# A change to a kernel

A Trainium2 kernel in Tile for eight cores. Each change is traced through the code before it is run; then its result is given, and at the end why.

## The inputs

From the reference program:

~~~python
kernel_name = 'mk_conv_preact_d1_conv_nhwc128_r4_3df941'
_drawn_inputs = setup_float32
def setup_float32(seed: int=0):
    np.random.seed(seed)
    _w = jnp.asarray
    def _rec_inputs():
        import jax
        import jax.numpy as jnp
        _gk = jax.random.key(0)
        x = -0.0003957 + 1 * jax.random.normal(jax.random.fold_in(_gk, 1), (32, 56, 56, 32), jnp.float32)
        return x
    x = _rec_inputs()
    def _L0_conv_setup():
        import jax, jax.numpy as jnp
        import numpy as np
        M_FILTERS = 5
        key = jax.random.key(0)
        ks = jax.random.split(key, 5)
        X = jax.random.normal(ks[0], (32, 56, 56, 32), dtype=jnp.float32)
        W = jax.random.normal(ks[1], (3, 3, 32, 32), dtype=jnp.float32) * 0.1
        beta = jax.random.normal(ks[2], (3,), dtype=jnp.float32)
        v = jax.random.normal(ks[3], (3,), dtype=jnp.float32) * 0.1
        bias = jax.random.normal(ks[4], (3,), dtype=jnp.float32) * 0.1
        return {'X': X, 'W': W, 'beta': beta, 'v': v, 'bias': bias, 'stride': 1}
    _L0_conv_all = _L0_conv_setup()
    _L0_conv_in = {k: v for k, v in _L0_conv_all.items() if k in ('W', 'beta', 'v', 'bias')}
    del _L0_conv_all
    return {'x': x, 'L0_conv_W': _L0_conv_in['W'], 'L0_conv_beta': _L0_conv_in['beta'], 'L0_conv_v': _L0_conv_in['v'], 'L0_conv_bias': _L0_conv_in['bias']}
def setup_float32(seed=0):
    import zlib
    import numpy as np
    out = dict(_drawn_inputs(seed))
    spreads = {}
    factors = {'L0_conv_bias': 34.0}
    for name, (base, spread) in spreads.items():
        noise = np.random.default_rng([zlib.crc32(name.encode()), seed]).standard_normal(out[name].shape)
        drawn = base * np.exp(spread * noise) if base else spread * noise
        out[name] = jnp.asarray(drawn.astype(out[name].dtype))
    for name, factor in factors.items():
        out[name] = (out[name] * factor).astype(out[name].dtype)
    return out
def setup_inputs():
    return {k: jnp.asarray(v).astype(jnp.bfloat16) for k, v in setup_float32(0).items()}
~~~

## The kernel

This version passes the check below.

~~~python
import ml_dtypes
import numpy as np
from concourse import mybir
from concourse.libnrt import PhysicalAddress, get_dma_mask_from_physical, logical_to_physical_core_id
H = 56
C = 32
HW = 28 * C
NB = 7
RP = 112
SLOT = {-1: 0, 6: 1, 7: 8, **{j: j + 2 for j in range(6)}}
ORDER = (6, 0, 1, 2, 3, 4, 5)
NW = 9216.0
NPIX = float(H * H)
EPS = 1e-5 * NPIX / 4
def input_shard_spec():
    return {"x": (("core_a", "core_b", "hbm"), None, None, None)}
def _const_table():
    p = np.arange(128)
    dl = (p[:, None] % 32 == p[None, :] % 32).astype(np.float32)
    g = p // 32
    ident = (p[:, None] == np.arange(128)[None, :]).astype(np.float32)
    smul = np.array([-1.0, -0.5, 0.5, 1.0])[g][:, None]
    coefn = np.array([[-1, 0, 0, 0, 1], [1, -1, 0, 0, 0], [0, 0, 1, -1, 0], [0, 0, 0, 1, -1]])[g]
    coefs = np.array([[2, 0, 0, 0, 2], [-2, 2, 0, 0, 0], [0, 0, -2, 2, 0], [0, 0, 0, -2, 2]])[g]
    sel = np.array([[-1, 0, 0, 0, -1], [1, -1, 0, 0, 0], [0, 0, 1, -1, 0], [0, 0, 0, 1, -1]])[g] * 0.5
    rows = np.array([[0, 0.5, -0.5, 0, 0], [0, 1, -1, 0, 0], [0, -2, 2, 0, 0], [0, 0, 0, 0, 144],
                     [0, 0, 0, 0, -2]])
    rows = np.tile(rows.reshape(1, -1), (128, 1))
    t = np.concatenate([smul, coefn, coefs, sel, rows, ident, dl], 1).astype(np.float32)
    return t.astype(ml_dtypes.bfloat16)
def kernel(tc, ins, outs):
    nc = tc.nc
    bf, f32 = mybir.dt.bfloat16, mybir.dt.float32
    OP, AF, ET = mybir.AluOpType, mybir.ActivationFunctionType, mybir.EngineType
    x, out = ins["x"], outs[0]
    w = ins["L0_conv_W"]
    xi = x.rearrange("i h (s w) c -> i (h s) (w c)", s=2)
    ov = out.rearrange("(r i) h (s w) c -> i (h s) r (w c)", r=8, s=2)
    V, A, T, P = nc.vector, nc.scalar, nc.tensor, nc.gpsimd
    tab = _const_table()
    chunks = (((0, 3), (3, 7), (7, 11), (11, 15), (15, 19), (19, 23), (23, 28)),
              ((0, 7), (7, 11), (11, 15), (15, 19), (19, 23), (23, 28)),
              ((0, 7), (7, 11), (11, 15), (15, 23), (23, 28)), ((0, 7), (7, 15), (15, 23), (23, 28)))
    stores = (((0, 11), (11, 19), (19, 28)),) * 2 + (((0, 15), (15, 28)),) * 2
    with tc.sbuf_pool(name="cst", bufs=1) as cst, tc.sbuf_pool(name="wrk", bufs=2) as wrk, \
            tc.psum_pool(name="pp", bufs=1) as pp:
        def bank(k, shape, dt=f32, name="ps"):
            return pp.tile(shape, dt, name=name, tag=f"b{k}")
        def ctile(shape, dt, name):
            return cst.tile(shape, dt, name=name)
        xs = [ctile([128 if i == 0 else RP, HW], bf, f"x{i}") for i in range(4)]
        wc = ctile([128, 72], bf, "wc")
        wq = ctile([128, 3, 3, C], bf, "wq")
        wi = ctile([128, 3, 3, C], bf, "wi")
        ct = ctile([128, tab.shape[1]], bf, "ct")
        par = ctile([128, 3, 3], bf, "par")
        St = [ctile([128, NB + 2, 116], bf, f"St{i}") for i in range(4)]
        land = [ctile([RP, 8, HW], bf, f"land{i}") for i in range(4)]
        one1 = ctile([128, 1], f32, "one1")
        oneb = ctile([128, 1], bf, "oneb")
        epst = ctile([128, 1], f32, "epst")
        onw = ctile([128, 128], f32, "onw")
        zb = ctile([128, 512], bf, "zb")
        Wt = ctile([128, 3, 6, C], bf, "Wt")
        G = ctile([128, 128], f32, "G")
        NI = ctile([128, 128], bf, "NI")
        BD = ctile([128, 3, 128], bf, "BD")
        SMUL = ct[:, 0:1]
        CN, CS, SEL, SELC, CCN, CCS, KN, KW = (ct[:, 1 + 5 * k:6 + 5 * k] for k in range(8))
        I128 = ct[:, 41:169]
        ident = ct[:RP, 41:41 + RP]
        DL = ct[:, 169:297]
        wqf = wq[:].rearrange("p a b o -> p (a b o)")
        def manual():
            return tc.manual_schedule(engines={ET.PE, ET.DVE, ET.Activation, ET.Pool, ET.SP})
        def kp(i):
            return 128 if i == 0 else RP
        with manual():
            def load(i):
                nc.sync.dma_start(out=xs[i][:RP], in_=xi[i])
            tabd = nc.inline_tensor(tab, name="ctab")
            wif = wi[:].rearrange("p a b o -> p (a b o)").bitcast(f32)
            P.memset(wif[32:64], 0.0)
            P.memset(wif[64:128], 0.0)
            V.memset(xs[0][:].bitcast(f32), 0.0)
            V.memset(zb[:].bitcast(f32), 0.0)
            V.memset(one1[:], 1.0)
            A.activation(out=one1[:], in_=one1[:], func=AF.Sqrt)
            nc.sync.dma_start(out=wc[:], in_=w.rearrange("a b i o -> (a b i o)").rearrange("(p f) -> p f", p=128))
            nc.sync.dma_start(out=ct[:], in_=tabd[:])
            nc.sync.dma_start(out=wi[:32].rearrange("i a b o -> i (a b) o"), in_=w.rearrange("a b i o -> i (a b) o"))
            load(0)
            for k, n in ((1, "L0_conv_v"), (0, "L0_conv_beta"), (2, "L0_conv_bias")):
                nc.sync.dma_start(out=par[:, k], in_=ins[n][:].partition_broadcast(128))
            for i in range(1, 4):
                load(i)
            V.memset(onw[:], 1.0 / NW)
            V.memset(oneb[:], 1.0)
            V.memset(epst[:], 1e-5)
            P.memset(Wt[:], 0.0)
            for i, t in enumerate(St):
                P.memset(t[:, :, 0:2], 0.0)
                P.memset(t[:, :, 114:116], 0.0)
                P.memset(t[:, 0], 0.0)
                P.memset(t[:, 8], 0.0)
                if i == 0:
                    P.tensor_scalar(out=G[:], in0=DL, scalar1=1.0 / NPIX, scalar2=None, op0=OP.mult)
            hv = ctile([128, 3], f32, "hv")
            nbs, bbs = ctile([128, 1], f32, "nbs"), ctile([128, 1], f32, "bbs")
            bb = ctile([128, 2, 3], f32, "bb")
            warm = bank(0, [128, 512], name="warm")
            def spin(n, cols):
                for _ in range(n):
                    T.matmul(warm[:, :cols], zb[:, :128], zb[:, :cols], start=True, stop=True)
            wacc = ctile([128, 2], f32, "wacc")
            wscr = ctile([128, 2, 72], f32, "wscr")
            spin(15, 128)
            V.tensor_scalar(out=wscr[:, 0], in0=wc[:], scalar1=1.0, scalar2=0.0, op0=OP.mult, op1=OP.add,
                            accum_out=wacc[:, 0:1])
            A.activation(out=wscr[:, 1], in_=wc[:], func=AF.Square, accum_out=wacc[:, 1:2])
            pw0 = bank(1, [128, 2], name="pw0")
            T.matmul(pw0[:], onw[:], wacc[:], start=True, stop=True)
            def gram(i, b):
                g = bank(b, [128, 128], name="g")
                for j in range(NB):
                    blk = xs[i][:, j * 128:(j + 1) * 128]
                    T.matmul(g[:, :128], blk, blk, start=j == 0, stop=j == NB - 1)
                return g
            def sums(i, b):
                g = bank(b, [128, 1], name="gs")
                for j in range(NB):
                    T.matmul(g[:], xs[i][:, j * 128:(j + 1) * 128], oneb[:kp(i)], start=j == 0, stop=j == NB - 1)
                return g
            xT = [ctile([128, NB, RP], bf, f"xT{i}") for i in range(4)]
            sx = [ctile([128, 3], f32, f"sx{i}") for i in range(4)]
            mm = [ctile([128, 3], f32, f"m{i}") for i in range(4)]
            tn = [ctile([128, 3], f32, f"tn{i}") for i in range(4)]
            def turn(i, b, k0=0, k1=NB):
                pt = bank(b, [128, k1 - k0, RP], bf, name="pt")
                for k in range(k0, k1):
                    j = ORDER[k]
                    T.transpose(pt[:, k - k0], xs[i][:, j * 128:(j + 1) * 128], ct[:kp(i), 41:41 + RP])
                return pt
            def keep(i, pt):
                A.activation(out=xT[i][:].rearrange("p k r -> p (k r)"), in_=pt[:].rearrange("p k r -> p (k r)"),
                             func=AF.Copy, accum_out=sx[i][:, 0:1])
                if i > 1:
                    A.mul(out=sx[i][:, 2:3], in_=sx[i][:, 0:1], mul=-1.0)
            def diag(i, g):
                scr = wrk.tile([128, 128], bf, name="scr", tag="scr")
                V.scalar_tensor_tensor(out=scr[:], in0=g[:], scalar=EPS, in1=NI[:], op0=OP.add, op1=OP.mult,
                                       accum_out=sx[i][:, 1:2])
            def group(i, b):
                if i == 1:
                    P.tensor_scalar(out=sx[i][:, 2:3], in0=sx[i][:, 0:1], scalar1=-1.0, scalar2=None, op0=OP.mult)
                pg = bank(b, [128, 3], name="pg")
                T.matmul(pg[:], G[:], sx[i][:], start=True, stop=True)
                return pg
            def thr_a(i, pg):
                V.tensor_scalar(out=mm[i][:, 0:1], in0=pg[:, 0:1], scalar1=pg[:, 2:3], scalar2=pg[:, 1:2],
                                op0=OP.mult, op1=OP.max)
            def thr_c(i, pg):
                A.activation(out=mm[i][:, 2:3], in_=pg[:, 1:2], func=AF.Sqrt, bias=mm[i][:, 0:1], scale=-1.0)
            def thr_d(i, pg):
                V.tensor_scalar(out=tn[i][:], in0=hv[:], scalar1=mm[i][:, 2:3], scalar2=pg[:, 0:1], op0=OP.mult,
                                op1=OP.add)
            def above(i, j0, j1, mid=None):
                u = [wrk.tile([128, j1 - j0, RP], bf, name=f"c{k}", tag=f"c{k}{j0}{j1}") for k in range(3)]
                for k in range(3):
                    if mid:
                        mid(k)
                    V.tensor_scalar(out=u[k][:], in0=xT[i][:, j0:j1], scalar1=tn[i][:, k:k + 1], scalar2=None,
                                    op0=OP.is_gt)
                return u
            def steps(i, j0, j1):
                u = [wrk.tile([128, j1 - j0, RP], bf, name=f"u{k}", tag=f"u{k}{j0}{j1}") for k in range(3)]
                for k in range(3):
                    V.tensor_scalar(out=u[k][:], in0=xT[i][:, j0:j1], scalar1=tn[i][:, k:k + 1],
                                    scalar2=b2[:, k:k + 1], op0=OP.is_gt, op1=OP.mult)
                return u
            def levels(i, j0, j1):
                Sd = St[i]
                u = steps(i, j0, j1)
                t = wrk.tile([128, j1 - j0, RP], bf, name="u3", tag=f"u3{j0}{j1}")
                V.scalar_tensor_tensor(out=t[:], in0=u[0][:], scalar=nbs[:], in1=u[1][:], op0=OP.add, op1=OP.add)
                V.tensor_tensor(out=Sd[:, j0 + 1:j1 + 1, 2:114], in0=t[:], in1=u[2][:], op=OP.add)
            def blend(u, j0, j1, b):
                ps = bank(b, [128, j1 - j0, RP], name="ps")
                for k in range(3):
                    T.matmul(ps[:], BD[:, k], u[k][:, j0:j1], start=k == 0, stop=k == 2)
                return ps
            def put(ps, Sd, j0, j1, eng=A):
                o = Sd[:, j0 + 1:j1 + 1, 2:114]
                if eng is A:
                    A.activation(out=o, in_=ps[:], func=AF.Identity, bias=nbs[:], scale=1.0)
                else:
                    V.tensor_scalar(out=o, in0=ps[:], scalar1=nbs[:], scalar2=None, op0=OP.add)
            def side(Sd, slot, h):
                return Sd[:, slot, 2:114].rearrange("p (r s) -> p r s", s=2)[:, :, h]
            def halo_a(Sd, copy=V.tensor_copy):
                copy(out=side(Sd, 0, 1), in_=side(Sd, SLOT[6], 0))
            def halo_b(Sd, copy=V.tensor_copy):
                copy(out=side(Sd, 8, 0), in_=side(Sd, SLOT[0], 1))
            def conv(i, a, b, bk):
                pc = bank(bk, [RP, 512], name="pc")
                n = (b - a) * C
                T.matmul(pc[:, :n], ident, xs[i][:RP, a * C:b * C], start=True, stop=False)
                todo = []
                for dy in range(3):
                    for j in range(-1, NB + 1):
                        lo, hi = max(a, 4 * j - 1), min(b, 4 * j + 5)
                        if lo < hi:
                            todo.append((dy, j, lo, hi))
                for k, (dy, j, lo, hi) in enumerate(todo):
                    p0 = lo - (4 * j - 1)
                    T.matmul(pc[:, (lo - a) * C:(hi - a) * C], St[i][:, SLOT[j], 2 * dy:2 * dy + RP],
                             Wt[:, dy, p0:p0 + hi - lo, :], start=False, stop=k == len(todo) - 1)
                return pc
            def evac(pc, i, a, b, eng=A):
                o, p = land[i][:, 0, a * C:b * C], pc[:, :(b - a) * C]
                if eng is A:
                    A.activation(out=o, in_=p, func=AF.Identity, bias=kc[:RP], scale=1.0)
                else:
                    V.tensor_scalar(out=o, in0=p, scalar1=kc[:RP], scalar2=None, op0=OP.add)
            pwq = bank(2, [128, 288], name="pwq")
            T.matmul(pwq[:], DL, wi[:].rearrange("p a b o -> p (a b o)"), start=True, stop=True)
            spin(3, 128)
            g0 = gram(0, 3)
            gs0 = sums(0, 4)
            pt0 = turn(0, 5, 0, 4)
            mean = ctile([128, 1], f32, "mean")
            nvar = ctile([128, 1], f32, "nvar")
            std = ctile([128, 1], f32, "std")
            tk = ctile([128, 1], f32, "tk")
            bins, cc_, nz = ctile([128, 2, 5], f32, "bins"), ctile([128, 2, 5], f32, "cc_"), ctile([128, 4], f32, "nz")
            sg, sgc = ctile([128, 3, 3, C], bf, "sg"), ctile([32, 3, 3, C], bf, "sgc")
            zscr = ctile([128, 360], bf, "zscr")
            V.tensor_scalar(out=NI[:], in0=I128, scalar1=-1.0, scalar2=None, op0=OP.mult)
            V.tensor_scalar(out=cc_[:, 1], in0=KW, scalar1=wacc[:, 0:1], scalar2=None, op0=OP.mult)
            V.tensor_scalar(out=nvar[:], in0=pw0[:, 0:1], scalar1=pw0[:, 0:1], scalar2=pw0[:, 1:2],
                            op0=OP.mult, op1=OP.subtract)
            V.tensor_copy(out=mean[:], in_=pw0[:, 0:1])
            A.activation(out=std[:], in_=nvar[:], func=AF.Sqrt, scale=-1.0)
            A.copy(out=wqf, in_=pwq[:])
            V.scalar_tensor_tensor(out=zscr[:, 288:], in0=wc[:], scalar=mean[:], in1=wc[:], op0=OP.is_gt, op1=OP.mult,
                                   accum_out=nz[:, 3:4])
            V.tensor_scalar(out=tk[:], in0=SMUL, scalar1=std[:], scalar2=mean[:], op0=OP.mult, op1=OP.add)
            A.activation(out=wscr[:, 0], in_=wc[:], func=AF.Sign, scale=-1.0, bias=mean[:], accum_out=nz[:, 2:3])
            V.scalar_tensor_tensor(out=cc_[:, 1], in0=CCS, scalar=nz[:, 3:4], in1=cc_[:, 1], op0=OP.mult, op1=OP.add)
            A.activation(out=sg[:].rearrange("p a b o -> p (a b o)"), in_=wqf, func=AF.Sign, scale=-1.0, bias=tk[:],
                         accum_out=nz[:, 0:1])
            V.scalar_tensor_tensor(out=zscr[:, :288], in0=wqf, scalar=tk[:], in1=wqf, op0=OP.is_gt, op1=OP.mult,
                                   accum_out=nz[:, 1:2])
            P.tensor_copy(out=cc_[:, 0], in_=KN)
            P.tensor_scalar(out=cc_[:, 0, 1:3], in0=CCN[:, 1:3], scalar1=nz[:, 2:3], scalar2=None, op0=OP.mult)
            for k in range(3):
                P.tensor_scalar(out=BD[:, k], in0=I128, scalar1=par[:, 0, k:k + 1], scalar2=2.0, op0=OP.mult,
                                op1=OP.mult)
            V.scalar_tensor_tensor(out=bins[:, 1], in0=CS, scalar=nz[:, 1:2], in1=cc_[:, 1], op0=OP.mult, op1=OP.add)
            diag(0, g0)
            A.copy(out=sx[0][:, 0:1], in_=gs0[:])
            A.mul(out=sx[0][:, 2:3], in_=gs0[:], mul=-1.0)
            V.scalar_tensor_tensor(out=bins[:, 0], in0=CN, scalar=nz[:, 0:1], in1=cc_[:, 0], op0=OP.mult, op1=OP.add)
            A.activation(out=sgc[:].rearrange("p a b o -> p (a b o)"), in_=wqf[:32], func=AF.Sign, scale=-1.0,
                         bias=mean[:32])
            b2 = ctile([128, 3], f32, "b2")
            V.tensor_scalar(out=hv[:], in0=par[:, 1], scalar1=-1.0, scalar2=0.5, op0=OP.mult, op1=OP.add)
            V.tensor_scalar(out=bb[:, 1], in0=par[:, 0], scalar1=-1.0, scalar2=0.0, op0=OP.mult, op1=OP.add,
                            accum_out=nbs[:])
            V.scalar_tensor_tensor(out=bb[:, 0], in0=par[:, 0], scalar=1.0, in1=par[:, 2], op0=OP.mult, op1=OP.mult,
                                   accum_out=bbs[:])
            pg0 = group(0, 2)
            pn = bank(1, [128, 2, 5], name="pn")
            T.matmul(pn[:], onw[:], bins[:], start=True, stop=True)
            A.copy(out=xT[0][:, 0:4], in_=pt0[:])
            ptb = turn(0, 0, 4, 7)
            pt1 = turn(1, 6)
            g1 = gram(1, 3)
            g2 = gram(2, 4)
            rr, ff, al = ctile([128, 5], f32, "rr"), ctile([128, 5], f32, "ff"), ctile([128, 2], f32, "al")
            fs = ctile([128, 2, 5], f32, "fs")
            Dm, Dc = ctile([128, 128], bf, "Dm"), ctile([32, 128], bf, "Dc")
            kc = ctile([128, 1], f32, "kc")
            thr_a(0, pg0)
            V.reciprocal(rr[:], pn[:, 0])
            V.tensor_tensor(out=ff[:], in0=pn[:, 1], in1=rr[:], op=OP.mult)
            P.tensor_tensor(out=kc[:], in0=ff[:, 4:5], in1=bbs[:], op=OP.mult)
            V.tensor_scalar(out=b2[:], in0=par[:, 0], scalar1=2.0, scalar2=None, op0=OP.mult)
            V.scalar_tensor_tensor(out=fs[:, 0], in0=ff[:], scalar=1.0, in1=SEL, op0=OP.mult, op1=OP.mult,
                                   accum_out=al[:, 0:1])
            V.scalar_tensor_tensor(out=fs[:, 1], in0=ff[:], scalar=1.0, in1=SELC, op0=OP.mult, op1=OP.mult,
                                   accum_out=al[:, 1:2])
            thr_c(0, pg0)
            A.copy(out=xT[0][:, 4:], in_=ptb[:])
            V.tensor_scalar(out=Dm[:], in0=DL, scalar1=al[:, 0:1], scalar2=None, op0=OP.mult)
            thr_d(0, pg0)
            V.tensor_scalar(out=Dc[:], in0=DL[:32], scalar1=al[:32, 1:2], scalar2=None, op0=OP.mult)
            keep(1, pt1)
            pw = bank(1, [128, 3, 3, C], name="pw")
            T.matmul(pw[:], Dm[:], sg[:, :, ::-1], start=True, stop=False)
            T.matmul(pw[:], Dc[:], sgc[:, :, ::-1], start=False, stop=True)
            u = above(0, 0, 4)
            for q in range(4):
                r = slice(32 * q, 32 * q + 32)
                A.copy(out=Wt[r, :, q:q + 3], in_=pw[r])
            ps0 = bank(7, [128, 2, RP], name="ps0")
            ps1 = bank(2, [128, 2, RP], name="ps1")
            for k in range(3):
                T.matmul(ps0[:], BD[:, k], u[k][:, 0:2], start=k == 0, stop=k == 2)
                T.matmul(ps1[:], BD[:, k], u[k][:, 2:4], start=k == 0, stop=k == 2)
            pt2 = turn(2, 5)
            pg1 = []
            def mid(k):
                if k == 1:
                    diag(1, g1)
                    pg1.append(group(1, 3))
                    put(ps0, St[0], 0, 2, V)
                elif k == 2:
                    halo_a(St[0])
                    thr_a(1, pg1[0])
            u = above(0, 4, 7, mid)
            put(ps1, St[0], 2, 4)
            pg = pg1[0]
            thr_c(1, pg)
            keep(2, pt2)
            diag(2, g2)
            thr_d(1, pg)
            def out(i, k, b, mid=None, eng=A):
                c = chunks[i][k]
                pc = conv(i, *c, b)
                if mid:
                    mid()
                evac(pc, i, *c, eng)
            ps = bank(6, [128, 3, RP], name="ps")
            for k in range(3):
                if k == 2:
                    out(0, 0, 0, eng=V)
                T.matmul(ps[:], BD[:, k], u[k][:], start=k == 0, stop=k == 2)
            put(ps, St[0], 4, 7, V)
            out(0, 1, 1)
            out(0, 2, 7)
            ua = above(1, 0, 4)
            halo_b(St[0])
            out(0, 3, 2)
            out(0, 4, 0)
            psa = blend(ua, 0, 4, 5)
            ub = above(1, 4, 7)
            put(psa, St[1], 0, 4)
            halo_a(St[1], A.copy)
            out(0, 5, 1)
            out(0, 6, 7)
            psb = blend(ub, 0, 3, 6)
            put(psb, St[1], 4, 7)
            halo_b(St[1], A.copy)
            out(1, 0, 2)
            out(1, 1, 0)
            pg = group(2, 3)
            thr_a(2, pg)
            thr_c(2, pg)
            thr_d(2, pg)
            levels(2, 0, 4)
            halo_a(St[2])
            levels(2, 4, 7)
            halo_b(St[2])
            out(1, 2, 1)
            out(1, 3, 7)
            g3 = gram(3, 4)
            pt3 = turn(3, 5)
            diag(3, g3)
            keep(3, pt3)
            out(1, 4, 2)
            out(1, 5, 0)
            pg = group(3, 3)
            thr_a(3, pg)
            thr_c(3, pg)
            thr_d(3, pg)
            levels(3, 0, 7)
            halo_a(St[3])
            halo_b(St[3])
            n = 0
            for i in range(2, 4):
                for k in range(len(chunks[i])):
                    out(i, k, (1, 7, 2, 0)[n % 4])
                    n += 1
        sends = [[[(c[0] * C, c[1] * C) for c in chunks[i] if a <= c[0] < b] for a, b in stores[i]] for i in range(4)]
        pieces = [(i, st[0][0], st[-1][1], st) for i in range(4) for st in sends[i]]
        with tc.collective(replica_groups=[list(range(8))], shared_outs=[t[:, 1:] for t in land], sems=len(pieces)) as cc:
            for arm in tc.SwitchCoreId([ET.Pool, ET.SP], n=512):
                r = arm.logical % 8
                me = arm.pa.phys
                if r == 0:
                    for i, _, f1, _ in pieces[:2]:
                        f0 = 0 if f1 == pieces[0][2] else pieces[0][2]
                        nc.sync.dma_start(out=ov[i, :, 0, f0:f1], in_=land[i][:, 0, f0:f1])
                    cc.wait_entry_barrier(synchronizes=[t[:, 1:] for t in land])
                    srcs = [logical_to_physical_core_id(arm.logical + s, arm.node_id_4, trn_type="TRN2")
                            for s in range(1, 8)]
                    inc = sum(bin(get_dma_mask_from_physical(s, me)).count("1") for s in srcs)
                    for k, (i, f0, f1, st) in enumerate(pieces):
                        cc.wait_inc(cc.sems[k], inc * len(st), acquire=[land[i][:, 1:, f0:f1]])
                        r0 = 1 if k < 2 else 0
                        nc.sync.dma_start(out=ov[i, :, r0:, f0:f1], in_=land[i][:, r0:, f0:f1])
                else:
                    dst = logical_to_physical_core_id(arm.logical - r, arm.node_id_4, trn_type="TRN2")
                    pa = PhysicalAddress.from_phys(dst, node_id=arm.node_id_4)
                    m = get_dma_mask_from_physical(me, dst)
                    for k, (i, _, _, st) in enumerate(pieces):
                        for f0, f1 in st:
                            cc.remote_dma(land[i][:, r, f0:f1], land[i][:, 0, f0:f1], remote_sem=cc.sems[k],
                                          pid=pa.pnc, routing_id=pa.rid, dma_engine_mask=m)
~~~

## The check

Each version is built for the chip and then run in the instruction-level simulator with its race detector on. The run must end, and the outputs must be finite and agree with the reference within bounds. A version can fail by a data race, a semaphore race, a deadlock, NaN or inf, wrong values, a read of memory that it has not written, or a refusal by the build. The simulator fills memory that was never written with NaN and refuses most reads of bytes that still belong to an earlier tile. Tile gives a tile its slot at its first write; tiles of one tag take their slots in the order in which the code first writes them, while other ready work may be reordered; a deadlock over slots is found when the kernel is built.

## Change 1, to the kernel above

~~~diff
--- before.py
+++ after.py
@@ -201,24 +201,29 @@
                 copy(out=side(Sd, 0, 1), in_=side(Sd, SLOT[6], 0))
             def halo_b(Sd, copy=V.tensor_copy):
                 copy(out=side(Sd, 8, 0), in_=side(Sd, SLOT[0], 1))
-            def conv(i, a, b, bk):
+            def conv(i, a, b, bk, skip=True):
                 pc = bank(bk, [RP, 512], name="pc")
-                n = (b - a) * C
-                T.matmul(pc[:, :n], ident, xs[i][:RP, a * C:b * C], start=True, stop=False)
+                if skip:
+                    T.matmul(pc[:, :(b - a) * C], ident, xs[i][:RP, a * C:b * C], start=True, stop=False)
                 todo = []
                 for dy in range(3):
                     for j in range(-1, NB + 1):
                         lo, hi = max(a, 4 * j - 1), min(b, 4 * j + 5)
                         if lo < hi:
                             todo.append((dy, j, lo, hi))
+                if not skip:
+                    todo.sort(key=lambda t: t[2:] != (a, b))
                 for k, (dy, j, lo, hi) in enumerate(todo):
                     p0 = lo - (4 * j - 1)
                     T.matmul(pc[:, (lo - a) * C:(hi - a) * C], St[i][:, SLOT[j], 2 * dy:2 * dy + RP],
-                             Wt[:, dy, p0:p0 + hi - lo, :], start=False, stop=k == len(todo) - 1)
+                             Wt[:, dy, p0:p0 + hi - lo, :], start=k == 0 and not skip, stop=k == len(todo) - 1)
                 return pc
-            def evac(pc, i, a, b, eng=A):
+            def evac(pc, i, a, b, eng=A, skip=True):
                 o, p = land[i][:, 0, a * C:b * C], pc[:, :(b - a) * C]
-                if eng is A:
+                if not skip:
+                    V.scalar_tensor_tensor(out=o, in0=p, scalar=kc[:RP], in1=xs[i][:RP, a * C:b * C], op0=OP.add,
+                                           op1=OP.add)
+                elif eng is A:
                     A.activation(out=o, in_=p, func=AF.Identity, bias=kc[:RP], scale=1.0)
                 else:
                     V.tensor_scalar(out=o, in0=p, scalar1=kc[:RP], scalar2=None, op0=OP.add)
@@ -325,12 +330,9 @@
             keep(2, pt2)
             diag(2, g2)
             thr_d(1, pg)
-            def out(i, k, b, mid=None, eng=A):
+            def out(i, k, b, eng=A, skip=True):
                 c = chunks[i][k]
-                pc = conv(i, *c, b)
-                if mid:
-                    mid()
-                evac(pc, i, *c, eng)
+                evac(conv(i, *c, b, skip), i, *c, eng, skip)
             ps = bank(6, [128, 3, RP], name="ps")
             for k in range(3):
                 if k == 2:
@@ -344,32 +346,31 @@
             out(0, 3, 2)
             out(0, 4, 0)
             psa = blend(ua, 0, 4, 5)
-            ub = above(1, 4, 7)
+            levels(1, 4, 7)
+            halo_b(St[1])
             put(psa, St[1], 0, 4)
             halo_a(St[1], A.copy)
-            out(0, 5, 1)
-            out(0, 6, 7)
-            psb = blend(ub, 0, 3, 6)
-            put(psb, St[1], 4, 7)
-            halo_b(St[1], A.copy)
+            out(0, 5, 1, skip=False)
+            out(0, 6, 7, skip=False)
+            pg = group(2, 3)
             out(1, 0, 2)
             out(1, 1, 0)
-            pg = group(2, 3)
             thr_a(2, pg)
             thr_c(2, pg)
             thr_d(2, pg)
-            levels(2, 0, 4)
+            levels(2, 0, 7)
             halo_a(St[2])
-            levels(2, 4, 7)
             halo_b(St[2])
             out(1, 2, 1)
             out(1, 3, 7)
+            out(1, 4, 2)
+            out(1, 5, 0)
             g3 = gram(3, 4)
             pt3 = turn(3, 5)
             diag(3, g3)
             keep(3, pt3)
-            out(1, 4, 2)
-            out(1, 5, 0)
+            for k in range(3):
+                out(2, k, (1, 7, 2)[k])
             pg = group(3, 3)
             thr_a(3, pg)
             thr_c(3, pg)
@@ -377,9 +378,9 @@
             levels(3, 0, 7)
             halo_a(St[3])
             halo_b(St[3])
-            n = 0
+            n = 3
             for i in range(2, 4):
-                for k in range(len(chunks[i])):
+                for k in range(3 if i == 2 else 0, len(chunks[i])):
                     out(i, k, (1, 7, 2, 0)[n % 4])
                     n += 1
         sends = [[[(c[0] * C, c[1] * C) for c in chunks[i] if a <= c[0] < b] for a, b in stores[i]] for i in range(4)]
@@ -389,16 +390,15 @@
                 r = arm.logical % 8
                 me = arm.pa.phys
                 if r == 0:
-                    for i, _, f1, _ in pieces[:2]:
-                        f0 = 0 if f1 == pieces[0][2] else pieces[0][2]
-                        nc.sync.dma_start(out=ov[i, :, 0, f0:f1], in_=land[i][:, 0, f0:f1])
+                    f1 = pieces[0][2]
+                    nc.sync.dma_start(out=ov[0, :, 0, :f1], in_=land[0][:, 0, :f1])
                     cc.wait_entry_barrier(synchronizes=[t[:, 1:] for t in land])
                     srcs = [logical_to_physical_core_id(arm.logical + s, arm.node_id_4, trn_type="TRN2")
                             for s in range(1, 8)]
                     inc = sum(bin(get_dma_mask_from_physical(s, me)).count("1") for s in srcs)
                     for k, (i, f0, f1, st) in enumerate(pieces):
                         cc.wait_inc(cc.sems[k], inc * len(st), acquire=[land[i][:, 1:, f0:f1]])
-                        r0 = 1 if k < 2 else 0
+                        r0 = int(k == 0)
                         nc.sync.dma_start(out=ov[i, :, r0:, f0:f1], in_=land[i][:, r0:, f0:f1])
                 else:
                     dst = logical_to_physical_core_id(arm.logical - r, arm.node_id_4, trn_type="TRN2")
~~~

### Trace

1. The hunks, in order.
 - `conv` gains `skip`. With `skip=False` the identity matmul over `xs[i]` is dropped, `todo` is sorted so that full-width entries come first, and the first tap carries `start=True`. PSUM tag `b{bk}` is touched.
 - `evac` gains `skip`. With `skip=False` it runs `V.scalar_tensor_tensor` with in0 in PSUM, `kc[:RP]` as scalar and `xs[i]` as in1, into `land[i][:, 0, ...]`.
 - `out` loses `mid` and gains `skip`.
 - Image 1: `above(1, 4, 7)`, `blend(ub, ...)` into bank 6 and its `put` become `levels(1, 4, 7)`; `halo_b(St[1])` moves to VectorE, ahead of `put(psa, ...)`.
 - `out(0, 5, 1)` and `out(0, 6, 7)` take `skip=False`. `group(2, 3)` moves before `out(1, 0, 2)`.
 - Image 2: one `levels(2, 0, 7)` replaces two calls. `out(1, 4, 2)` and `out(1, 5, 0)` move before `gram(3, 4)`. Three outs of image 2 move before `group(3, 3)`; the tail starts with `n = 3`.
 - Rank 0: one early store instead of two, and `r0 = int(k == 0)`.

2. Sorting in `conv` for `out(0, 5, 1, skip=False)`: chunk (19, 23). The ranges of j are [4j-1, 4j+5): j=4 gives 15..21, so lo=19, hi=21; j=5 gives 19..25, so 19..23; j=6 gives 23..29, so lo=23, hi=23, dropped. Thus `todo` has (dy,4,19,21) and (dy,5,19,23) for three dy. The key is `t[2:] != (a, b)`; `t[2:]` is (lo, hi), a tuple. The three j=5 entries come first. The first matmul, `start=True`, writes all 4*32=128 columns; the rest accumulate. Does every column get its base? Yes.

3. `out(0, 6, 7, skip=False)`: chunk (23, 28). j=5 gives 23..25; j=6 gives 23..28 (min(28,29)); j=7 gives 27..33, so 27..28. The full-width entry is j=6, with three dy. The first writes 160 columns with `start=True`. Weight slices: j=6, p0=23-23=0, `Wt[:, dy, 0:5]`; j=5, p0=4, 4:6; j=7, p0=0, 0:1. All lie within six. The sum is the old one without the identity term. On the first-tap flag, the Trainium skill says `first_mm` clears bits of the bank and overwrites; the remaining five or eight taps then accumulate. Does `start=k == 0 and not skip` stay False for the other calls? With `skip=True` it is False for every k, as before.

4. `evac` with `skip=False`: `out = (p + kc) + xs`. Are the operands legal? One tensor input in PSUM (`pc`, f32), one in SBUF (`xs[i][:RP, ...]`, bf16), and a [112,1] f32 scalar. The Trainium skill's PSUM page allows one PSUM tensor input for VectorE. All start at partition 0, so no quadrant question arises. Widths: for (19,23) o is [112,128], p [112,128], xs [112,128]. The value matches identity plus bias: identity times bf16 x is exact. xs[0] rows 0..111 come from `load(0)`. `kc` was written by `P.tensor_tensor`. The check of arithmetic closes.

5. Does `out(0, 5, ...)` see a complete `St[0]`? It reads slots for j=4, 5 and 6/7: 6, 7, 1, 8. `put(ps, St[0], 4, 7, V)` writes slots 5..7; slot 8 comes from `halo_b(St[0])`, earlier in the code. SLOT[6] is 1, written by `put(ps0, St[0], 0, 2, V)`. Unchanged.

6. `levels(1, 4, 7)`. `steps` writes three tiles `u0..u2` with tags `u{k}47`, [128,3,112] bf16. `tn[1]` is written by `thr_d(1, pg)`; `b2` by VectorE earlier; `nbs` earlier. Formula: sum over k of 2*beta_k*[x>t_k], plus nbs = -sum beta. The old path used BD = 2*beta on the diagonal plus nbs. Is the index set the same? `xT[1][:, 4:7]` goes to slots 5:8. Before, `put(psb, St[1], 4, 7)` wrote `j0 + 1:j1 + 1` = 5:8. Same. The `u` values are bf16 of 2*beta*1: b2 is f32 of a bf16 value times 2, exact. The intermediate `t` is rounded to bf16; images 2 and 3 go through the same arithmetic. In the old path PSUM kept fp32 until one rounding; the new one adds roundings of relative 2^-9 in image 1's slots 5..7, comparable with bf16 output rounding.

7. Order within image 1. `halo_b(St[1])` copies `side(Sd, SLOT[0], 1)` to `side(Sd, 8, 0)`. SLOT comes from `{-1: 0, 6: 1, 7: 8, **{j: j + 2 for j in range(6)}}`, so SLOT[0] = 2. Slot 2 is ORDER index k=1, which is xT index 1 (ORDER[1]=0). It is therefore written by `put(psa, St[1], 0, 4)`, which writes slots 1..4. In the new code the lines read:
 `levels(1, 4, 7)`, `halo_b(St[1])`, `put(psa, St[1], 0, 4)`, `halo_a(St[1], A.copy)`.
 So does `halo_b` read slot 2 before its producer in program order? Yes: the dependency tracking makes the later `put` wait for the read, not the reverse.

8. What does slot 2 hold at that read? `St[1]` is memset in slots 0 and 8 and in columns 0:2 and 114:116 of all slots. `side` takes `Sd[:, slot, 2:114]`, the interior. Slot 2's interior, columns 2..113, has no earlier writer for image 1: `P.memset(t[:, 0], 0.0)` covers slot 0, `P.memset(t[:, 8], 0.0)` slot 8, and the first interior write is `put(psa, St[1], 0, 4)`. `levels(1, 4, 7)` writes only slots 5..7. `St[i]` is one `ctile` per image in a pool with bufs=1 and its own name, so no other tile's data was there.

9. Could the old order have hidden the same thing? In the old code `put(psa, ...)` precedes `halo_b(St[1], A.copy)`, and for images 2 and 3 `levels` over 0:4 or 0:7 precedes both halos. Image 0 has `put(ps0, St[0], 0, 2, V)` before `halo_b(St[0])`. Only image 1 after the change is reversed. To test the other reading: does `halo_b` perhaps use a slot of indices 4..6? Slot 8 stands for j=7, the right-side block neighbour of j=6, whose half 0 is the other half's j=0 block. j=0 is slot 2, xT index 1, confirmed by `ORDER = (6, 0, 1, ...)`: index 0 is j=6, slot 1; index 1 is j=0, slot 2. `halo_a` reads SLOT[6]=1, also from the first group, and stands after `put`. So the read in `halo_b` is of unwritten bytes.

10. What happens at that read? SBUF bytes never written are NaN in the simulator, and the copy is `V.tensor_copy` bf16 to bf16 on 128 partitions. Since the manual schedule keeps the code's order on VectorE and `put` on ScalarE must wait for the read of slot 2, no schedule supplies the data. The NaN copy would either be refused as a read of unwritten memory or move into slot 8 and then through the j=7 taps of chunk (23,28) into the output. The tile `St[1]` has been written in part, so a tile-level check would not see it missing; an element-level one would.

11. Remaining places, PSUM tags. Bank 3: `pg1` was group(1,3), read by `thr_d(1, pg)`; group(2,3) is allocated after that in code and reads `sx[2]`, written by `keep(2, pt2)` and `diag(2, g2)`. Bank 6 loses its `psb`; nothing follows it there. Bank 4: g2 is read by `diag(2, g2)` before `gram(3, 4)`. Bank 5: psa is read by `put` before `turn(3, 5)`. Bank sequence for outs: 1,7,2,0 for image 1's (2..5), then 1,7,2 for image 2, then n=3 gives 0, then 1,7,2,0 for image 3. Each evac precedes the next user of the bank in code.

12. Image 2: `levels(2, 0, 7)` and `levels(3, 0, 7)` share tags `u{k}07` with bufs=2, so both have slots. Four tags of [128,3,112] bf16 at "47" already existed for image 2; the four "04" tags go (4*2*896 bytes), and the `c{k}47` tags stay from image 0. No space growth.

13. Rank 0: the early store covers `ov[0, :, 0, :f1]` with f1 = pieces[0][2] = 11*32 = 352. For k=0, r0=1; for k=1, r0=0 stores row 0 and rows 1..7 of columns 352 to 608. `int(k == 0)` gives each column of row 0 one store. Semaphore counts `inc * len(st)` are untouched.

14. Weighing. One fault is certain on every schedule: `halo_b(St[1])` reads slot 2 of `St[1]` before any write. The rest closes. The remaining split is how it first shows: bytes that no instruction has written hold NaN, and the copy carries it into slot 8, so either the read is named as uninitialised or NaN is caught on the way. The check lists a read of memory not written as its own failure, yet it describes the simulator as filling such memory with NaN and refusing only reads of an earlier tile's bytes. `St[1]` never held an earlier tile, so a NaN caught at the copy or later is the likelier message. The forecast is a failure by NaN, with the uninitialised read as the near alternative.

Verdict before the run: it produces NaN or inf (chance of passing: 3 in 100).

### Result

The version read memory that it had not written, or went out of bounds.

~~~text
concourse.bass_interp.WorkerFailure: Worker process crashed during simulation: 1 (exit code 1), 2 (exit code 1), 3 (exit code 1), 4 (exit code 1), 5 (exit code 1), 6 (exit code 1), 7 (exit code 1), 8 (exit code 1)
Worker 1 raised RuntimeError: Attempt to read data for sbuf tensor St1_113 (id: 16) accessed memory that's uninitialized
(The other workers' errors are in this exception's `raised`, and on stderr.)
~~~

## Trying a fix

Steps 7 to 9 found it: tensor `St1_113` (id 16), named by worker 1, is `St[1]`, whose unwritten slot 2 `halo_b(St[1])` reads. The repair must place `put(psa, St[1], 0, 4)` before that copy; no other printed halo copy precedes its source.

~~~diff
--- before.py
+++ after.py
@@ -348,6 +348,6 @@
             psa = blend(ua, 0, 4, 5)
             levels(1, 4, 7)
+            put(psa, St[1], 0, 4)
             halo_b(St[1])
-            put(psa, St[1], 0, 4)
             halo_a(St[1], A.copy)
             out(0, 5, 1, skip=False)
~~~

The `put` now writes slots 1 to 4 before VectorE copies slot 2 into slot 8, so the read has a tracked producer. VectorE newly waits for ScalarE there, but that `put` needs only earlier evacuations and `blend(ua, 0, 4, 5)`, so no cycle arises. Counts and space are unchanged. The remaining risk is a hidden second fault, chiefly in the `skip=False` taps or the extra bf16 rounding of image 1; both look sound. Chance of passing: 92 in 100.

The patched version passed the check.

The run confirms that `halo_b(St[1])` after its producer passes the check with change 1's other hunks in place; it tested none alone, and the version was not run on a chip. The patch cures the fault. It gives up the copy's start before the `put`, and the VectorE evacuations of `out(0, 5, ...)` and `out(0, 6, ...)` queue behind that wait. The forecast's "needs only" is false: that `put` also reads `nbs`.

## Why change 1 failed

Dependencies follow code order: a read placed before its producer can only hold that producer back. That the never-written bytes of `St[1]` are refused when this copy reads them comes from the message. Before the change, `put(psa, St[1], 0, 4)` stood ahead of the halo copy. The order is as wrong on a chip: slot 8 would take whatever SBUF held, and the j=7 taps of image 1's chunk (23, 28) would add it to the output.

The trace in hindsight. The outcome was missed although the cause was right; steps 7 to 9 decided it and hold. Step 14 is false in "a NaN caught at the copy or later is the likelier message": the simulator refused the read itself as uninitialised. Its inference that only an earlier tile's bytes are refused was a guess, and step 10 had left both outcomes open. Step 10's doubt whether a partly written tile would be seen is settled: `St[1]` was partly written and the read was still refused. Step 5 is loose in giving `out(0, 5, ...)` the slots 1 and 8: by step 2 its chunk takes only j=4 and j=5, slots 6 and 7, and `out(0, 6, ...)` reads slots 1 and 8. Step 11 is false in "then 1,7,2,0 for image 3": image 2 has five chunks, so n=3 and n=4 give its last two banks 0 and 1, and image 3 takes 7, 2, 0, 1. Neither slip bears on the fault. The patched version shows that the other hunks, including `skip=False`, pass together in the simulator.

To carry over. When a halo copy is moved across the calls that fill a tile, map its slot through the index table (`SLOT`, `ORDER`) and check that the call writing that slot still precedes it in code order.
